# A change to a kernel

A Trainium2 kernel in Tile. Each change is traced through the code before it is run; then its result is given, and at the end why.

## The kernel

This version passes the check below.

~~~python
from contextlib import ExitStack
import numpy as np
import concourse.bass as bass
import concourse.tile as tile
from concourse import mybir
from concourse._compat import with_exitstack
F32 = mybir.dt.float32
U8 = mybir.dt.uint8
AF = mybir.ActivationFunctionType
ALU = mybir.AluOpType
AX = mybir.AxisListType
PSUM = bass.MemoryType.PSUM
P = 128
NT, FT = 8, 16
DI, DS, DC = 32, 16, 4
NQ = 4
NJ = DI * DS // P
DJ = DI // NJ
NG = 4
CG = P // NG
WIN = 8
ROWS = 4
NS = ROWS * P
BAND = 8
GN_EPS = 1e-5
BN_EPS = 1e-5
LN_MIN = 2.0**-6
def _constants(H):
    parts = {}
    neg = np.zeros((NJ, NQ, DJ, NQ, P), np.float32)
    red = np.zeros((P, NQ, NQ, DJ), np.float32)
    gsum = np.zeros((2, NQ, DS, 2, NJ, NQ, DJ), np.float32)
    for q in range(NQ):
        for e in range(DJ):
            neg[:, q, e, q, _state(e)] = -1.0
            red[_state(e), q, q, e] = 1.0
        for g in range(2):
            gsum[g, q, :, g, :, q, :] = 1.0
    parts["neg"] = neg.reshape(P, -1)
    parts["red"] = red.reshape(P, -1)
    parts["gsum"] = gsum.reshape(P, -1)
    parts["group"] = np.kron(np.eye(NG), np.full((CG, CG), 1.0 / CG)).astype(np.float32)
    parts["ident"] = np.eye(P, dtype=np.float32)
    parts["neghalf"] = np.full((P, CG), -0.5, np.float32)
    return _packed(parts)
def _state(e):
    return np.arange(DS) + P - DS if e == DJ - 1 else np.arange(DS) * (DJ - 1) + e
def _bilinear(n):
    m = n // WIN
    at = np.arange(n, dtype=np.float32) * np.float32((m - 1) / (n - 1))
    i0 = np.clip(np.floor(at).astype(np.int32), 0, m - 2)
    return i0, (at - i0.astype(np.float32)).astype(np.float32)
def _segments(n):
    i0, _ = _bilinear(n)
    return [(k, int(np.argmax(i0 == k)), int(np.argmax(i0 == k) + (i0 == k).sum())) for k in range(n // WIN - 1)]
def _upsampling(H):
    iy, fy = _bilinear(H)
    ix, fx = _bilinear(P)
    wx = np.zeros((P // WIN, P), np.float32)
    wx[ix, np.arange(P)] = 1.0 - fx
    wx[ix + 1, np.arange(P)] += fx
    up = np.zeros((2, 4, P // WIN, H // WIN, ROWS, P), np.float32)
    for h in range(H):
        y0, r = divmod(h, WIN)
        for y, f in ((iy[h], 1.0 - fy[h]), (iy[h] + 1, fy[h])):
            if f != 0:
                up[r // ROWS, y - y0 + 1, :, y0, r % ROWS] = f * wx
    return up.reshape(P, -1)
def _packed(parts):
    cols, at = {}, 0
    for name, a in parts.items():
        cols[name] = (at, at + a.shape[1])
        at += a.shape[1]
    return np.ascontiguousarray(np.concatenate(list(parts.values()), axis=1)), cols
def _mamba_layout(w):
    f32 = np.float32
    win, wcv, wx = w["in_proj_w"], w["conv1d_w"], w["x_proj_w"]
    def half(a):
        a = a.reshape(*a.shape[:-2], 2, NQ, NJ, DJ)
        return np.ascontiguousarray(np.swapaxes(a, -3, -2)).reshape(*a.shape[:-4], 2 * P)
    pin = np.zeros((P, NT, DI), f32)
    pcv = np.zeros((P, NT, DI), f32)
    pz = np.zeros((P, NT, DI), f32)
    for t in range(NT):
        pz[t * FT : (t + 1) * FT, t, :] = win[DI:, :].T
        for k in range(DC):
            s = t - (DC - 1) + k
            if s >= 0:
                pin[s * FT : (s + 1) * FT, t, :] = win[:DI, :].T
                pcv[s * FT : (s + 1) * FT, t, :] = wcv[:, 0, k][None, :]
    pdt1 = np.zeros((NJ, NQ, DJ, NJ, NQ, DJ), f32)
    pdt2 = np.zeros((NJ, NQ, DJ, NJ, NQ, DJ), f32)
    pb = np.zeros((NJ, NQ, DJ, NQ, DS), f32)
    pc = np.zeros((NJ, NQ, DJ, NQ, DS), f32)
    alog = np.zeros((NJ, NQ, DJ, NQ, P), f32)
    po = np.zeros((P, NT, DI), f32)
    by_d = wx.reshape(-1, NJ, DJ)
    for q in range(NQ):
        pdt1[:, q, :, :, q, :] = by_d[0][:, :, None, None]
        pdt2[:, q, :, :, q, :] = w["dt_proj_w"][:, 0].reshape(NJ, DJ)[None, None, :, :]
        pb[:, q, :, q, :] = by_d[1 : 1 + DS].transpose(1, 2, 0)
        pc[:, q, :, q, :] = by_d[1 + DS :].transpose(1, 2, 0)
        for e in range(DJ):
            alog[:, q, e, q, _state(e)] = w["A_log"].reshape(NJ, DJ, DS)[:, e, :]
    for t in range(NT):
        po[t * FT : (t + 1) * FT, t, :] = w["out_proj_w"]
    one = np.ones((NT, 1), f32)
    fold, fcols = _packed({"in": half(pin), "cv": half(pcv), "dt1": pdt1.reshape(P, P), "dt2": pdt2.reshape(P, P)})
    keep, kcols = _packed(
        {
            "z": half(pz),
            "xb": pb.reshape(P, -1),
            "xcm": pc.reshape(P, -1),
            "d": half(one * w["D"][None, :])[:P, None],
            "out": half(po).reshape(P, 2, P).transpose(2, 1, 0).reshape(P, -1),
            "conv_b": w["conv_b"][:, None],
            "conv1d_b": half(one * w["conv1d_b"][None, :])[:P, None],
            "dt_b": half(one * w["dt_proj_b"][None, :])[:P, None],
            "gn_w": w["gn_w"][:, None],
            "gn_b": w["gn_b"][:, None],
        }
    )
    return (
        {"conv": _conv_layout(w["conv_w"]), "fold": fold, "alog": alog.reshape(P, -1), "keep": keep},
        {"fold": fcols, "keep": kcols},
    )
def _conv_layout(w):
    return np.ascontiguousarray(w.transpose(1, 2, 3, 0).reshape(P, 9 * P))
def _load_band(nc, pool, src, r0, rows, H):
    xb = pool.tile([P, rows + 2, P + 2], F32, tag="band", name="band")
    lo, hi = max(r0 - 1, 0), min(r0 + rows + 1, H)
    nc.gpsimd.memset(xb[:, :, 0 : P + 2 : P + 1], 0.0)
    if lo == r0:
        nc.gpsimd.memset(xb[:, 0, :], 0.0)
    if hi == r0 + rows:
        nc.gpsimd.memset(xb[:, rows + 1, :], 0.0)
    nc.sync.dma_start(out=xb[:, lo - r0 + 1 : hi - r0 + 1, 1 : P + 1], in_=src[:, lo:hi, :])
    return xb
def _rstd(nc, pool, var, eps, tag):
    v = pool.tile([P, 1], F32, tag=tag + "v", name="rstd_v")
    r = pool.tile([P, 1], F32, tag=tag + "r", name="rstd_r")
    t = pool.tile([P, 1], F32, tag=tag + "t", name="rstd_t")
    nc.vector.tensor_scalar_add(v, var, eps)
    nc.scalar.activation(t, v, AF.Sqrt)
    nc.vector.reciprocal(r, t)
    nc.vector.tensor_tensor(t, r, r, ALU.mult)
    nc.vector.tensor_tensor(t, t, v, ALU.mult)
    nc.vector.tensor_scalar(t, t, -0.5, 1.5, ALU.mult, ALU.add)
    nc.vector.tensor_tensor(r, r, t, ALU.mult)
    return r
def _affine(nc, pool, mean, rstd, gamma, beta, tag):
    s = pool.tile([P, 1], F32, tag=tag + "s", name="aff_s")
    t = pool.tile([P, 1], F32, tag=tag + "b", name="aff_t")
    nc.vector.tensor_tensor(s, rstd, gamma, ALU.mult)
    nc.vector.tensor_tensor(t, mean, s, ALU.mult)
    nc.vector.tensor_tensor(t, beta, t, ALU.subtract)
    return s, t
def _layer_weights(nc, pool, dram, cols, con):
    kc = cols["keep"]
    conv = pool.tile([P, 9, P], F32, tag="conv", name="conv")
    nc.sync.dma_start(out=conv.rearrange("p a b -> p (a b)"), in_=dram["conv"])
    fold = pool.tile([P, cols["fold"]["dt2"][1]], F32, tag="fold", name="fold")
    nc.sync.dma_start(out=fold, in_=dram["fold"])
    keep = pool.tile([P, kc["gn_b"][1]], F32, tag="keep", name="keep")
    nc.sync.dma_start(out=keep, in_=dram["keep"])
    rep = pool.tile([P, NQ, P], F32, tag="rep", name="rep")
    nc.sync.dma_start(out=rep.rearrange("p a b -> p (a b)"), in_=dram["alog"])
    def f(name):
        a, b = cols["fold"][name]
        return fold[:, a:b]
    def k(name):
        a, b = kc[name]
        return keep[:, a:b]
    w_in = pool.tile([P, 2, P], F32, tag="w_in", name="w_in")
    nc.vector.tensor_tensor(w_in.rearrange("p a b -> p (a b)"), f("in"), f("cv"), ALU.mult)
    w_dt = pool.tile([P, P], F32, tag="w_dt", name="w_dt")
    nc.vector.tensor_tensor(w_dt, f("dt1"), f("dt2"), ALU.mult)
    flat = rep.rearrange("p a b -> p (a b)")
    nc.scalar.activation(flat, flat, AF.Exp)
    nc.vector.tensor_tensor(flat, flat, con["neg"], ALU.mult)
    return {
        "conv": conv,
        "in": w_in,
        "z": k("z").rearrange("p (a b) -> p a b", a=2),
        "dt": w_dt,
        "rep": rep,
        "xb": k("xb"),
        "xcm": k("xcm"),
        "d": k("d"),
        "out": k("out").rearrange("p (a b) -> p a b", a=2),
        "conv_b": k("conv_b"),
        "conv1d_b": k("conv1d_b"),
        "dt_b": k("dt_b"),
        "gn_w": k("gn_w"),
        "gn_b": k("gn_b"),
    }
SPAN = NT - 1
BAND_AT = -22.0
CONV_AT = (-12.75, -12.7, -11.6, -11.5, -11.35, -11.25, -11.2, -11.05, -10.85)
TURN_AT = -10.5
IN_AT = (-10.0, -9.75, -9.65, -9.05)
SILU_AT = -8.52
BC_AT = (-8.25, -7.45)
DT_AT = (-7.85, -6.7)
SOFTPLUS_AT = -5.62
PROD_AT = -6.85
OWN_AT = (-6.3, -5.8)
U_AT, OWN_U_AT = -5.0, -4.3
STORE_AT = -4.15
LOAD_AT, INJECT_AT = -3.7, -1.8
REP_AT = -1.2
SUM_AT = 0.35
D_AT = (1.25, 4.2)
V_AT = (3.79, 7.39)
OUT_AT, STATS_AT, KEEP_AT = 7.9, 12.5, 13.85
def _mamba(tc, src, w, con, dst, scratch, stats, H):
    nc = tc.nc
    ctx = ExitStack()
    bandp = ctx.enter_context(tc.tile_pool(name="bandp", bufs=2))
    seq = ctx.enter_context(tc.tile_pool(name="seq", bufs=2))
    tmp = ctx.enter_context(tc.tile_pool(name="tmp", bufs=2))
    st = ctx.enter_context(tc.tile_pool(name="st", bufs=1))
    ps_set = ctx.enter_context(tc.tile_pool(name="ps_set", bufs=3, space=PSUM))
    ps_y = ctx.enter_context(tc.tile_pool(name="ps_y", bufs=1, space=PSUM))
    ps_one = ctx.enter_context(tc.tile_pool(name="ps_one", bufs=1, space=PSUM))
    red = con["red"].rearrange("p (q d) -> p q d", q=NQ)
    gsum = con["gsum"].rearrange("p (g d) -> p g d", g=2)
    ntile = H // ROWS
    live = {}
    bands = {}
    def one():
        return ps_one.tile([P, NS], F32, tag="one", name="one")
    def band(k):
        b, r0 = divmod(k * ROWS, H)
        bands[k * ROWS // BAND] = _load_band(nc, bandp, src[b], r0, BAND, H)
    def conv(k, tap):
        if tap == 0:
            live[k] = {"py": one(), "band": bands[k * ROWS // BAND]}
        xb, py = live[k]["band"], live[k]["py"]
        r = (k * ROWS) % BAND
        kh, kw = divmod(tap, 3)
        nc.tensor.matmul(
            py.rearrange("p (r w) -> p r w", r=ROWS),
            lhsT=w["conv"][:, tap, :],
            rhs=xb[:, r + kh : r + kh + ROWS, kw : kw + P],
            start=(tap == 0),
            stop=(tap == 8),
        )
        if tap == 8:
            yc = live[k]["yc"] = tmp.tile([P, NS], F32, tag="yc", name="yc")
            nc.scalar.activation(yc, py, AF.Identity, bias=w["conv_b"])
    def turn(k):
        s = live[k]
        p = one()
        for r in range(ROWS):
            nc.tensor.transpose(p[:, r * P : (r + 1) * P], s["yc"][:, r * P : (r + 1) * P], con["ident"])
        s["y"] = tmp.tile([P, NS], F32, tag="y", name="y")
        nc.scalar.copy(s["y"], p)
    def project(k, i, g):
        s = live[k]
        if (i, g) == (0, 0):
            s["xc"] = seq.tile([P, 2, NS], F32, tag="xc", name="xc")
            s["zs"] = seq.tile([P, 2, NS], F32, tag="zs", name="zs", bufs=3)
        p = one()
        nc.tensor.matmul(p, lhsT=w[("in", "z")[i]][:, g, :], rhs=s["y"], start=True, stop=True)
        if i == 0:
            nc.scalar.activation(s["xc"][:, g, :], p, AF.Identity, bias=w["conv1d_b"])
        else:
            nc.scalar.copy(s["zs"][:, g, :], p)
    def silu(k):
        for name in ("xc", "zs"):
            nc.scalar.activation(live[k][name], live[k][name], AF.Silu)
    def step(k, g):
        s = live[k]
        if g == 0:
            s["dt"] = seq.tile([P, 2, NS], F32, tag="dt", name="dt")
        p = one()
        nc.tensor.matmul(p, lhsT=w["dt"], rhs=s["xc"][:, g, :], start=True, stop=True)
        nc.scalar.activation(s["dt"][:, g, :], p, AF.Identity, bias=w["dt_b"])
    def softplus(k):
        nc.scalar.activation(live[k]["dt"], live[k]["dt"], AF.Softplus)
    def scaled(k):
        s = live[k]
        u = s["u"] = seq.tile([P, 2, NS], F32, tag="u", name="u")
        nc.gpsimd.tensor_tensor(u, s["dt"], s["xc"], ALU.mult)
    def store(k):
        s = live[k]
        su = s["su"] = scratch.tile([NT, DJ, NJ, NS], F32, tag="su", name="su")
        for g in range(2):
            for j in range(NJ):
                nc.sync.dma_start(
                    out=su[g * NQ : (g + 1) * NQ, :, j, :].rearrange("q e s -> (q e) s"),
                    in_=s["u"][j * NQ * DJ : (j + 1) * NQ * DJ, g, :],
                )
        sb = s["sb"] = scratch.tile([NT - 1, DS, 2, NS], F32, tag="sb", name="sb")
        for i, at in enumerate((0, DS)):
            nc.sync.dma_start(
                out=sb[:, :, i].rearrange("t n s -> (t n) s"), in_=s["bc"][at : at + P - DS, i, :]
            )
    def inout(k, i):
        s = live[k]
        if i == 0:
            s["bc"] = tmp.tile([P, 2, NS], F32, tag="bc", name="bc")
        p = one()
        for g in range(2):
            nc.tensor.matmul(
                p[g * NQ * DS : (g + 1) * NQ * DS, :],
                lhsT=w[("xb", "xcm")[i]],
                rhs=s["xc"][:, g, :],
                start=True,
                stop=True,
            )
        nc.scalar.copy(s["bc"][:, i, :], p)
    def product(k):
        s = live[k]
        s["prod"] = tmp.tile([P, NS], F32, tag="prod", name="prod")
        nc.gpsimd.tensor_tensor(s["prod"], s["bc"][:, 0, :], s["bc"][:, 1, :], ALU.mult)
    def own(k, g):
        s = live[k]
        if g == 0:
            s["t1"] = seq.tile([P, 2, NS], F32, tag="t1", name="t1")
        p = one()
        nc.tensor.matmul(p, lhsT=gsum[:, g, :], rhs=s["prod"], start=True, stop=True)
        nc.scalar.copy(s["t1"][:, g, :], p)
    def own_u(k):
        s = live[k]
        nc.gpsimd.tensor_tensor(s["t1"], s["t1"], s["u"], ALU.mult)
        nc.scalar.activation(s["xc"], s["xc"], AF.Copy, scale=w["d"])
        nc.gpsimd.tensor_tensor(s["t1"], s["t1"], s["xc"], ALU.add)
    def load(k, t):
        s = live[k]
        n = P - DS
        ur = s["ur", t] = st.tile([P, NJ, NS], F32, tag="ur", name="ur", bufs=3)
        u = s["su"][t]
        nc.sync.dma_start(out=ur[:n], in_=u[: DJ - 1].unsqueeze(0).to_broadcast([DS, DJ - 1, NJ, NS]))
        nc.sync.dma_start(out=ur[n:], in_=u[DJ - 1].unsqueeze(0).to_broadcast([DS, NJ, NS]))
        m = s["bc", t] = st.tile([P, 2, NS], F32, tag="bcr", name="bcr", bufs=5)
        b = s["sb"][t]
        nc.sync.dma_start(out=m[:n], in_=b.unsqueeze(1).to_broadcast([DS, DJ - 1, 2, NS]))
        nc.sync.dma_start(out=m[n:], in_=b)
    def inject(k, t):
        s = live[k]
        b = s["h", t] = st.tile([P, NJ, NS], F32, tag="h", name="h", bufs=4)
        nc.gpsimd.tensor_tensor(b, s["ur", t], s["bc", t][:, 0].unsqueeze(1).to_broadcast([P, NJ, NS]), ALU.mult)
    def decay(k, t):
        s = live[k]
        g, q = divmod(t, NQ)
        a = s["a", t] = [ps_set.tile([P, 2, NS], F32, tag="set", name="set") for _ in range(2)]
        for j in range(NJ):
            r = slice(j * NQ * DJ, (j + 1) * NQ * DJ)
            nc.tensor.matmul(
                a[j // 2][:, j % 2, :],
                lhsT=w["rep"][r, q, :],
                rhs=s["dt"][r, g, :],
                start=True,
                stop=True,
                tile_position=(r.start, 0),
            )
        for x in a:
            nc.scalar.activation(x, x, AF.Exp)
    def token(k, t, jp):
        s = live[k]
        if jp == 0:
            s["r", t] = st.tile([P, NJ, NS], F32, tag="r", name="r", bufs=2)
        pt = s["a", t][jp]
        js = slice(2 * jp, 2 * jp + 2)
        nc.vector.tensor_tensor(pt, pt, s["h", t - 1][:, js, :], ALU.mult)
        nc.vector.tensor_tensor(
            s["r", t][:, js, :], pt, s["bc", t - 1][:, 1].unsqueeze(1).to_broadcast([P, 2, NS]), ALU.mult
        )
        if t < NT - 1:
            nc.vector.tensor_tensor(s["h", t][:, js, :], pt, s["h", t][:, js, :], ALU.add)
    def through(k, g):
        s = live[k]
        s["ys", g] = ps_y.tile([P, NS], F32, tag="ys", name="ys")
        nc.tensor.matmul(s["ys", g], lhsT=con["ident"], rhs=s["t1"][:, g, :], start=True, stop=False)
    def gather(k, t):
        s = live[k]
        g, q = divmod(t, NQ)
        r = s.pop(("r", t))
        for j in range(NJ):
            a = j * NQ * DJ
            nc.tensor.matmul(
                s["ys", g][a : a + NQ * DJ, :],
                lhsT=red[:, q, :],
                rhs=r[:, j, :],
                start=False,
                stop=(q == NQ - 1),
                tile_position=(0, a),
            )
    def gate(k, g):
        s = live[k]
        v = s["v", g] = seq.tile([P, NS], F32, tag=f"v{g}", name="v")
        nc.vector.tensor_tensor(v, s["ys", g], s["zs"][:, g, :], ALU.mult)
    def out(k):
        s = live[k]
        po = ps_y.tile([P, NS], F32, tag="ys", name="po")
        for r in range(ROWS):
            for g in range(2):
                nc.tensor.matmul(
                    po[:, r * P : (r + 1) * P],
                    lhsT=s["v", g][:, r * P : (r + 1) * P],
                    rhs=w["out"][:, g, :],
                    start=(g == 0),
                    stop=(g == 1),
                )
        o = s["o"] = tmp.tile([P, NS], F32, tag="o", name="o")
        nc.scalar.copy(o, po)
    def spread(k):
        nc.vector.bn_stats(stats[:, k // ntile, k % ntile, :], live[k]["o"])
    def keep(k):
        b, r0 = divmod(k * ROWS, H)
        nc.sync.dma_start(
            out=dst[b][:, r0 : r0 + ROWS, :].rearrange("p r w -> p (r w)"), in_=live.pop(k)["o"]
        )
    todo = []
    def put(k, at, f, *args):
        todo.append((k * SPAN + at, len(todo), f, (k, *args)))
    for k in range(len(src) * ntile):
        if k * ROWS % BAND == 0:
            put(k, BAND_AT, band)
        for tap in range(9):
            put(k, CONV_AT[tap], conv, tap)
        put(k, TURN_AT, turn)
        for n in range(4):
            put(k, IN_AT[n], project, *divmod(n, 2))
        put(k, SILU_AT, silu)
        for i in range(2):
            put(k, BC_AT[i], inout, i)
        for g in range(2):
            put(k, DT_AT[g], step, g)
        put(k, SOFTPLUS_AT, softplus)
        put(k, PROD_AT, product)
        put(k, U_AT, scaled)
        for g in range(2):
            put(k, OWN_AT[g], own, g)
        put(k, OWN_U_AT, own_u)
        put(k, STORE_AT, store)
        for t in range(NT - 1):
            put(k, LOAD_AT + t, load, t)
            put(k, INJECT_AT + t, inject, t)
        for t in range(1, NT):
            put(k, REP_AT + t, decay, t)
            for jp in range(2):
                put(k, t - 1 + jp / 2, token, t, jp)
            put(k, SUM_AT + t, gather, t)
        for g in range(2):
            put(k, D_AT[g], through, g)
            put(k, V_AT[g], gate, g)
        put(k, OUT_AT, out)
        put(k, STATS_AT, spread)
        put(k, KEEP_AT, keep)
    E = mybir.EngineType
    with tc.manual_schedule(engines={E.PE, E.Activation, E.DVE, E.Pool, E.SP}):
        for _, _, f, args in sorted(todo, key=lambda x: x[:2]):
            f(*args)
    ctx.close()
def _norm(nc, sp, pp, w, con, stats, b):
    mv = sp.tile([P, 2], F32, tag=f"mv{b}", name="mv")
    nc.vector.bn_aggr(mv, stats[:, b].rearrange("p a b -> p (a b)"))
    pm = pp.tile([P, 1], F32, tag="one", name="pm")
    nc.tensor.matmul(pm, lhsT=con["group"], rhs=mv[:, 0:1], start=True, stop=True)
    mean = sp.tile([P, 1], F32, tag=f"mean{b}", name="mean")
    nc.vector.tensor_copy(mean, pm)
    dev = sp.tile([P, 1], F32, tag=f"dev{b}", name="dev")
    nc.vector.tensor_tensor(dev, mv[:, 0:1], mean, ALU.subtract)
    nc.vector.tensor_tensor(dev, dev, dev, ALU.mult)
    nc.vector.tensor_tensor(dev, dev, mv[:, 1:2], ALU.add)
    pv = pp.tile([P, 1], F32, tag="one", name="pv")
    nc.tensor.matmul(pv, lhsT=con["group"], rhs=dev, start=True, stop=True)
    rstd = _rstd(nc, sp, pv, GN_EPS, f"gn{b}")
    return _affine(nc, sp, mean, rstd, w["gn_w"], w["gn_b"], f"gn{b}")
def _gates(tc, src, w, con, y, stats, wm, b1, up, dst, H):
    nc = tc.nc
    B = len(src)
    nh, nw = H // WIN, P // WIN
    npair = nw // 2
    with tc.tile_pool(name="dg", bufs=2) as dp, tc.tile_pool(name="dg1", bufs=1) as sp, tc.tile_pool(
        name="ps_t", bufs=2, space=PSUM
    ) as pst, tc.tile_pool(name="ps_g", bufs=1, space=PSUM) as psg:
        norm = [_norm(nc, sp, psg, w, con, stats, b) for b in range(B)]
        weights = sp.tile([P, nh, ROWS * P], F32, tag="up", name="up")
        nc.sync.dma_start(out=weights.rearrange("p y n -> p (y n)"), in_=up)
        hidden = []
        for b in range(B):
            h = sp.tile([CG, nh + 3, nw], F32, tag=f"hid{b}", name="hid")
            nc.gpsimd.memset(h, 0.0)
            hidden.append(h)
        order = [(b, y0) for b in range(B) for y0 in range(nh)]
        live = {at: {} for at in order}
        def by_row(a, windows=True):
            if windows:
                return a.rearrange("p x r w -> p r x w")
            return a.rearrange("p r (x w) -> p r x w", x=nw)
        def load(b, y0):
            s = live[b, y0]
            rows = slice(y0 * WIN, (y0 + 1) * WIN)
            s["g"] = dp.tile([P, WIN, P], F32, tag="g", name="g", bufs=4)
            nc.sync.dma_start(out=s["g"], in_=y[b][:, rows, :])
            s["xr"] = dp.tile([P, WIN, P], F32, tag="xr", name="xr", bufs=4)
            nc.sync.dma_start(out=s["xr"], in_=src[b][:, rows, :])
        def residual(b, y0):
            s = live[b, y0]
            g, xr = s.pop("g"), s.pop("xr")
            nc.scalar.activation(g, g, AF.Silu, bias=norm[b][1], scale=norm[b][0])
            s["x"] = dp.tile([P, nw, WIN, WIN], F32, tag="x1", name="x1", bufs=14)
            nc.gpsimd.tensor_tensor(by_row(s["x"]), by_row(xr, False), by_row(g, False), ALU.add)
        def turn(b, y0):
            s = live[b, y0]
            x = s["x"].rearrange("p x r w -> p (x r w)")
            pt = pst.tile([P, npair, P], F32, tag="pt", name="pt")
            for k in range(npair):
                nc.tensor.transpose(pt[:, k, :], x[:, k * P : (k + 1) * P], con["ident"])
            s["xt"] = dp.tile([P, npair, P], F32, tag="xt", name="xt")
            nc.vector.tensor_copy(s["xt"], pt)
            s["xq"] = dp.tile([P, npair, P], F32, tag="xq", name="xq")
            nc.scalar.activation(s["xq"], pt, AF.Square)
            sq = dp.tile([P, nw, WIN * WIN], F32, tag="sq", name="sq")
            nc.scalar.activation(sq.rearrange("p x r -> p (x r)"), x, AF.Square)
            s["nsq"] = dp.tile([P, nw], F32, tag="nsq", name="nsq")
            nc.vector.tensor_reduce(s["nsq"], sq, AX.X, ALU.add)
            nc.vector.tensor_scalar_mul(s["nsq"], s["nsq"], -0.5)
        def density(b, y0):
            s = live[b, y0]
            xt, xq, nsq = s.pop("xt"), s.pop("xq"), s.pop("nsq")
            pg = psg.tile([P, 2, 512], F32, tag="pg", name="pg")
            tiles = [(a, a * P // 2, g * CG) for g in range(NG) for a in range(2)]
            for a, pa, c0 in tiles:
                nc.tensor.matmul(
                    pg[c0 : c0 + CG, a, : npair * CG],
                    lhsT=con["neghalf"][pa : pa + P // 2, :],
                    rhs=xq[pa : pa + P // 2, :, c0 : c0 + CG],
                    start=True,
                    stop=False,
                )
            for k in range(npair):
                for a, pa, c0 in tiles:
                    xg = xt[pa : pa + P // 2, k, c0 : c0 + CG]
                    nc.tensor.matmul(
                        pg[c0 : c0 + CG, a, k * CG : (k + 1) * CG],
                        lhsT=xg,
                        rhs=xg,
                        start=False,
                        stop=(k == npair - 1),
                    )
            kk = s["kk"] = dp.tile([P, 2, npair, CG], F32, tag="kk", name="kk", bufs=3)
            nc.vector.tensor_tensor(
                kk,
                pg[:, :, : npair * CG].rearrange("p a (k d) -> p a k d", k=npair),
                nsq.rearrange("p (k a) -> p a k", a=2).unsqueeze(3).to_broadcast([P, 2, npair, CG]),
                ALU.add,
            )
            nc.gpsimd.tensor_scalar_min(kk, kk, 0.0)
            nc.scalar.activation(kk, kk, AF.Exp)
        def total(b, y0):
            s = live[b, y0]
            s["den"] = dp.tile([P, 2, npair], F32, tag="den", name="den")
            nc.vector.tensor_reduce(s["den"], s.pop("kk"), AX.X, ALU.add)
        def hide(b, y0):
            p = psg.tile([CG, nw], F32, tag="one", name="ph")
            nc.tensor.matmul(
                p, lhsT=wm["w1"], rhs=live[b, y0].pop("den").rearrange("p a k -> p k a"), start=True, stop=True
            )
            nc.scalar.activation(hidden[b][:, y0 + 1, :], p, AF.Relu, bias=b1, scale=1.0 / CG)
        def gate(b, y0):
            s = live[b, y0]
            p = psg.tile([P, P], F32, tag="one", name="pz")
            h = hidden[b][:, y0 : y0 + 4, :].rearrange("p y x -> p (y x)")
            for a in range(0, P, P // 2):
                nc.tensor.matmul(p[a : a + P // 2, :], lhsT=h, rhs=wm["w2"], start=True, stop=False)
                nc.tensor.matmul(p[a : a + P // 2, :], lhsT=wm["one"], rhs=wm["b2"], start=False, stop=True)
            s["e"] = dp.tile([P, P], F32, tag="e", name="e")
            nc.scalar.activation(s["e"], p, AF.Exp, scale=-1.0)
        def gain(b, y0):
            e = live[b, y0]["e"]
            nc.vector.tensor_scalar_add(e, e, 1.0)
            nc.vector.reciprocal(e, e)
            nc.vector.tensor_scalar_add(e, e, 0.5)
        def spread(b, y0):
            s = live[b, y0]
            pu = s["pu"] = pst.tile([P, 2 * ROWS, P], F32, tag="pt", name="pu")
            for n in range(2):
                q = slice(n * P // 2, (n + 1) * P // 2)
                nc.tensor.matmul(
                    pu[:, n * ROWS : (n + 1) * ROWS, :].rearrange("p r w -> p (r w)"),
                    lhsT=s["e"][q, :],
                    rhs=weights[q, y0, :],
                    start=True,
                    stop=True,
                )
        def apply(b, y0):
            s = live[b, y0]
            o = s["o"] = dp.tile([P, WIN, P], F32, tag="o", name="o")
            nc.vector.tensor_tensor(by_row(o, False), by_row(s["pu"], False), by_row(s["x"]), ALU.mult)
        def keep(b, y0):
            nc.sync.dma_start(out=dst[b][:, y0 * WIN : (y0 + 1) * WIN, :], in_=live.pop((b, y0))["o"])
        N = len(order)
        stages = ((0, turn), (1, density), (2, total), (3, hide), (5, gate), (6, gain), (6, spread), (7, apply), (7, keep))
        E = mybir.EngineType
        with tc.manual_schedule(engines={E.PE, E.Activation, E.DVE, E.Pool, E.SP}):
            for n in range(-6, N + 8):
                if n % 2 == 0:
                    for m in range(max(n + 4, 0), min(n + 6, N)):
                        load(*order[m])
                    for m in range(max(n + 2, 0), min(n + 4, N)):
                        residual(*order[m])
                for lag, stage in stages:
                    if 0 <= n - lag < N:
                        stage(*order[n - lag])
def _basic_block(tc, src, y, norm, x3, w1, w2, bn, out, B, H):
    nc = tc.nc
    pairs = BAND // 2
    with tc.tile_pool(name="bb", bufs=1) as cp, tc.tile_pool(name="bband", bufs=2) as bp, tc.tile_pool(
        name="ps_c", bufs=2, space=PSUM
    ) as pp:
        def combined():
            return bp.tile([P, 4, pairs, P + 2], F32, tag="comb", name="comb")
        bnc = cp.tile([P, 4], F32, tag="bnc", name="bnc")
        nc.sync.dma_start(out=bnc, in_=bn)
        ws = []
        for n, wd in enumerate((w1, w2)):
            room = [combined().rearrange("p a b c -> p (a b c)")[:, : 9 * P] for _ in range(2)]
            wt, sg = room
            nc.sync.dma_start(out=wt, in_=wd)
            nc.scalar.activation(sg, wt, AF.Sign)
            nc.vector.tensor_tensor(sg, sg, wt, ALU.subtract)
            nc.vector.tensor_tensor(wt, wt, sg, ALU.add)
            u = cp.tile([P, 4, 3, P], F32, tag=f"u{n}", name=f"u{n}")
            g = wt.rearrange("p (k t c) -> p k t c", k=3, t=3)
            half = sg.rearrange("p (k t c) -> p k t c", k=3, t=3)
            nc.vector.tensor_copy(u[:, 0:4:3], g[:, 0:3:2])
            nc.vector.tensor_tensor(half[:, 0], g[:, 0], g[:, 2], ALU.add)
            nc.vector.tensor_tensor(u[:, 1], half[:, 0], g[:, 1], ALU.add)
            nc.vector.tensor_tensor(u[:, 2], half[:, 0], g[:, 1], ALU.subtract)
            nc.vector.tensor_scalar_mul(u[:, 1:3], u[:, 1:3], 0.5)
            ws.append(u)
        Y = cp.tile([P, B, H, P], F32, tag="Y", name="Y")
        def combine(xb):
            v = combined()
            d = [xb[:, k : k + BAND - 1 : 2, :] for k in range(4)]
            nc.gpsimd.tensor_tensor(v[:, 0], d[0], d[2], ALU.subtract)
            nc.vector.tensor_tensor(v[:, 1], d[1], d[2], ALU.add)
            nc.vector.tensor_tensor(v[:, 2], d[2], d[1], ALU.subtract)
            nc.gpsimd.tensor_tensor(v[:, 3], d[1], d[3], ALU.subtract)
            return v
        def conv(u, v, b, r0, stats):
            m = pp.tile([P, 4, pairs, P], F32, tag="m", name="m")
            for i in (1, 2, 0, 3):
                for kw in range(3):
                    nc.tensor.matmul(
                        m[:, i],
                        lhsT=u[:, i, kw, :],
                        rhs=v[:, i, :, kw : kw + P],
                        start=(kw == 0),
                        stop=(kw == 2),
                    )
            m1 = bp.tile([P, pairs, P], F32, tag="m1", name="m1")
            nc.scalar.copy(m1, m[:, 1])
            rows = Y[:, b, r0 : r0 + BAND, :]
            y0, y1 = rows[:, 0:BAND:2, :], rows[:, 1:BAND:2, :]
            nc.vector.tensor_tensor(y0, m1, m[:, 2], ALU.add)
            nc.vector.tensor_tensor(y1, m1, m[:, 2], ALU.subtract)
            nc.vector.tensor_tensor(y0, y0, m[:, 0], ALU.add)
            nc.vector.tensor_tensor(y1, y1, m[:, 3], ALU.subtract)
            for n in range(BAND // ROWS):
                nc.vector.bn_stats(
                    stats[:, (b * H + r0) // ROWS + n, :],
                    rows[:, n * ROWS : (n + 1) * ROWS, :].rearrange("p r w -> p (r w)"),
                )
        def affine(stats, n):
            mv = cp.tile([P, 2], F32, tag=f"mv{n}", name="mv")
            nc.vector.bn_aggr(mv, stats.rearrange("p a b -> p (a b)"))
            rstd = _rstd(nc, cp, mv[:, 1:2], BN_EPS, f"bn{n}")
            return _affine(nc, cp, mv[:, 0:1], rstd, bnc[:, 2 * n : 2 * n + 1], bnc[:, 2 * n + 1 : 2 * n + 2], f"bn{n}")
        def rest():
            return bp.tile([P, BAND + 2, P], F32, tag="xs", name="xs", bufs=3)
        bands = [(b, r0) for b in range(B) for r0 in range(0, H, BAND)]
        def convolve(u, band, n):
            stats = cp.tile([P, B * H // ROWS, 6], F32, tag="st", name="st")
            v = combine(band(*bands[0]))
            for k, at in enumerate(bands):
                ahead = combine(band(*bands[k + 1])) if k + 1 < len(bands) else None
                conv(u, v, *at, stats)
                v = ahead
            return affine(stats, n)
        def first(b, r0):
            xb = _load_band(nc, bp, y[b], r0, BAND, H)
            lo, hi = max(r0 - 1, 0), min(r0 + BAND + 1, H)
            xs = rest()[:, : hi - lo, :]
            nc.sync.dma_start(out=xs, in_=src[b][:, lo:hi, :])
            x = xb[:, lo - r0 + 1 : hi - r0 + 1, 1 : P + 1]
            nc.scalar.activation(x, x, AF.Silu, bias=norm[b][1], scale=norm[b][0])
            nc.gpsimd.tensor_tensor(x, x, xs, ALU.add)
            nc.scalar.dma_start(out=x3[b][:, r0 : r0 + BAND, :], in_=xb[:, 1 : BAND + 1, 1 : P + 1])
            return xb
        s1, t1 = convolve(ws[0], first, 0)
        last = {}
        def second(b, r0):
            hb = bp.tile([P, BAND + 2, P + 2], F32, tag="band", name="hband")
            nc.gpsimd.memset(hb[:, :, 0 : P + 2 : P + 1], 0.0)
            if r0 == 0:
                nc.gpsimd.memset(hb[:, 0, :], 0.0)
                top = 1
            else:
                nc.gpsimd.tensor_copy(hb[:, 0:2, 1 : P + 1], last[b][:, BAND : BAND + 2, 1 : P + 1])
                top = 2
            end = BAND + 2
            if r0 + BAND == H:
                end -= 1
                nc.gpsimd.memset(hb[:, end, :], 0.0)
            nc.scalar.activation(
                hb[:, top:end, 1 : P + 1], Y[:, b, r0 + top - 1 : r0 + end - 1, :], AF.Relu, bias=t1, scale=s1
            )
            last[b] = hb
            return hb
        s2, t2 = convolve(ws[1], second, 1)
        for b, r0 in bands:
            xr = rest()[:, :BAND, :]
            nc.sync.dma_start(out=xr, in_=x3[b][:, r0 : r0 + BAND, :])
            nc.vector.scalar_tensor_tensor(xr, Y[:, b, r0 : r0 + BAND, :], s2, xr, ALU.mult, ALU.add)
            nc.scalar.activation(xr, xr, AF.Relu, bias=t2)
            nc.scalar.dma_start(out=out[b, :, r0 : r0 + BAND, :], in_=xr)
@with_exitstack
def _program(ctx, tc, d, cols, out):
    nc = tc.nc
    B, _, H, _ = d["x"].shape
    dram = ctx.enter_context(tc.tile_pool(name="dram", bufs=1, space=bass.MemoryType.DRAM))
    x2 = [dram.tile([P, H, P], F32, tag=f"x2_{b}", name=f"x2_{b}") for b in range(B)]
    x3 = [dram.tile([P, H, P], F32, tag=f"x3_{b}", name=f"x3_{b}") for b in range(B)]
    scratch = ctx.enter_context(tc.tile_pool(name="scratch", bufs=3, space=bass.MemoryType.DRAM))
    npool = ctx.enter_context(tc.tile_pool(name="norm", bufs=1))
    with tc.tile_pool(name="const", bufs=1) as cp, tc.tile_pool(name="wts", bufs=1) as wp:
        cc = cols["const"]
        ct = cp.tile([P, cc["neghalf"][1]], F32, tag="ct", name="ct")
        nc.sync.dma_start(out=ct, in_=d["const"])
        con = {k: ct[:, a:b] for k, (a, b) in cc.items()}
        w1 = cp.tile([P, CG], F32, tag="w1", name="w1")
        nc.sync.dma_start(out=w1, in_=d["w1t"])
        w2 = cp.tile([CG, 2 * P + P // 2], F32, tag="w2", name="w2")
        nc.sync.dma_start(out=w2, in_=d["w2b"])
        b1 = cp.tile([CG, 1], F32, tag="b1", name="b1")
        nc.sync.dma_start(out=b1, in_=d["b1"])
        wm = {"w1": w1, "w2": w2[:, :P], "b2": w2[:, P : 2 * P], "one": w2[:, 2 * P :]}
        y = [dram.tile([P, H, P], F32, tag=f"y_{b}", name=f"y_{b}") for b in range(B)]
        def layer(src, n):
            w = _layer_weights(nc, wp, {k: d[f"L{n}_{k}"] for k in ("conv", "fold", "alog", "keep")}, cols[n], con)
            stats = wp.tile([P, B, H // ROWS, 6], F32, tag="stats", name="stats")
            _mamba(tc, src, w, con, y, scratch, stats, H)
            return w, stats
        x = [d["x"][b] for b in range(B)]
        w, stats = layer(x, 0)
        _gates(tc, x, w, con, y, stats, wm, b1, d["up"], x2, H)
        w, stats = layer(x2, 2)
        with tc.tile_pool(name="ps_n", bufs=1, space=PSUM) as pp:
            norm = [_norm(nc, npool, pp, w, con, stats, b) for b in range(B)]
    _basic_block(tc, x2, y, norm, x3, d["L3_w1"], d["L3_w2"], d["L3_bn"], out, B, H)
def _host_layout(inputs):
    x = np.ascontiguousarray(inputs["x"])
    dev, cols = {"x": x}, {}
    dev["const"], cols["const"] = _constants(x.shape[2])
    for n in (0, 2):
        pre = f"L{n}_conv_"
        arrays, cols[n] = _mamba_layout({k[len(pre) :]: np.asarray(v) for k, v in inputs.items() if k.startswith(pre)})
        dev.update({f"L{n}_{k}": v for k, v in arrays.items()})
    dev["w1t"] = np.ascontiguousarray(np.asarray(inputs["L1_conv_w1"]).T)
    w2b = np.zeros((CG, 2 * P + P // 2), np.float32)
    w2b[:, :P] = np.asarray(inputs["L1_conv_w2"]).T
    w2b[0, P : 2 * P] = np.asarray(inputs["L1_conv_b2"])
    w2b[:, 2 * P :] = 1.0
    dev["w2b"] = w2b
    dev["b1"] = np.ascontiguousarray(np.asarray(inputs["L1_conv_b1"])[:, None])
    dev["up"] = _upsampling(x.shape[2])
    for k in ("w1", "w2"):
        dev[f"L3_{k}"] = _conv_layout(np.asarray(inputs[f"L3_conv_{k}"]))
    dev["L3_bn"] = np.ascontiguousarray(
        np.stack([np.asarray(inputs[f"L3_conv_{k}"]) for k in ("gamma1", "beta1", "gamma2", "beta2")], axis=1)
    )
    return dev, cols
def kernel(**inputs):
    import concourse.bacc as _bacc
    from concourse.bass_utils import run_bass_kernel_spmd as _run
    dev, cols = _host_layout(inputs)
    nc = _bacc.Bacc("TRN2", target_bir_lowering=False, num_devices=1)
    arrays, aps = {}, {}
    for name, a in dev.items():
        arrays[f"in_{name}_dram"] = a
        aps[name] = nc.dram_tensor(f"in_{name}_dram", a.shape, mybir.dt.from_np(a.dtype), kind="ExternalInput").ap()
    out = nc.dram_tensor("out_0_dram", dev["x"].shape, F32, kind="ExternalOutput").ap()
    with tile.TileContext(nc) as tc:
        _program(tc, aps, cols, out)
    r = _run(nc, [arrays], core_ids=[0])
    return r.results[0]["out_0_dram"]
~~~

## The check

Each version is built for the chip and then run in the instruction-level simulator with its race detector on. The run must end, and the outputs must be finite and agree with the reference within bounds. A version can fail by a data race, a semaphore race, a deadlock, NaN or inf, wrong values, a read of memory that it has not written, or a refusal by the build. The simulator fills memory that was never written with NaN and refuses most reads of bytes that still belong to an earlier tile. Tile gives a tile its slot at its first write; tiles of one tag take their slots in the order in which the code first writes them, while other ready work may be reordered; a deadlock over slots is found when the kernel is built. The race detector takes semaphore waits and drains, with what follows from them, as order. Queue order serves between TensorE's matmuls and transposes, except in the row-tile case below; on another engine it does not order a compute instruction's write after an earlier compute instruction's read, whatever the distance. It also counts as data races, when nothing orders them, two engines on one PSUM bank and 32-partition quadrant, reads included; two matmuls from different row tiles of one tiling mode into one bank and quadrant; and two Pool instructions in which different Q7 cores both read or both write the same 16 partitions, the cores being counted from each operand's start partition. A wait on an engine's compute instruction covers its earlier compute instructions. Most reads of SBUF or PSUM bytes last written under another tensor's name are refused, padding included.

## Change 1, to the kernel above

~~~diff
--- before.py
+++ after.py
@@ -478,7 +478,7 @@
     with tc.tile_pool(name="dg", bufs=2) as dp, tc.tile_pool(name="dg1", bufs=1) as sp, tc.tile_pool(
         name="ps_t", bufs=2, space=PSUM
     ) as pst, tc.tile_pool(name="ps_g", bufs=1, space=PSUM) as psg:
-        norm = [_norm(nc, sp, psg, w, con, stats, b) for b in range(B)]
+        norm = {}
         weights = sp.tile([P, nh, ROWS * P], F32, tag="up", name="up")
         nc.sync.dma_start(out=weights.rearrange("p y n -> p (y n)"), in_=up)
         hidden = []
@@ -503,7 +503,7 @@
             s = live[b, y0]
             g, xr = s.pop("g"), s.pop("xr")
             nc.scalar.activation(g, g, AF.Silu, bias=norm[b][1], scale=norm[b][0])
-            s["x"] = dp.tile([P, nw, WIN, WIN], F32, tag="x1", name="x1", bufs=14)
+            s["x"] = dp.tile([P, nw, WIN, WIN], F32, tag="x1", name="x1", bufs=15)
             nc.gpsimd.tensor_tensor(by_row(s["x"]), by_row(xr, False), by_row(g, False), ALU.add)
         def turn(b, y0):
             s = live[b, y0]
@@ -515,15 +515,17 @@
             nc.vector.tensor_copy(s["xt"], pt)
             s["xq"] = dp.tile([P, npair, P], F32, tag="xq", name="xq")
             nc.scalar.activation(s["xq"], pt, AF.Square)
-            sq = dp.tile([P, nw, WIN * WIN], F32, tag="sq", name="sq")
-            nc.scalar.activation(sq.rearrange("p x r -> p (x r)"), x, AF.Square)
-            s["nsq"] = dp.tile([P, nw], F32, tag="nsq", name="nsq")
-            nc.vector.tensor_reduce(s["nsq"], sq, AX.X, ALU.add)
+            s["sq"] = dp.tile([P, nw, WIN * WIN], F32, tag="sq", name="sq")
+            nc.scalar.activation(s["sq"].rearrange("p x r -> p (x r)"), x, AF.Square)
+        def norms(b, y0):
+            s = live[b, y0]
+            s["nsq"] = dp.tile([P, nw], F32, tag="nsq", name="nsq", bufs=3)
+            nc.vector.tensor_reduce(s["nsq"], s.pop("sq"), AX.X, ALU.add)
             nc.vector.tensor_scalar_mul(s["nsq"], s["nsq"], -0.5)
-        def density(b, y0):
-            s = live[b, y0]
-            xt, xq, nsq = s.pop("xt"), s.pop("xq"), s.pop("nsq")
-            pg = psg.tile([P, 2, 512], F32, tag="pg", name="pg")
+        def gram(b, y0):
+            s = live[b, y0]
+            xt, xq = s.pop("xt"), s.pop("xq")
+            pg = s["pg"] = psg.tile([P, 2, 512], F32, tag="pg", name="pg")
             tiles = [(a, a * P // 2, g * CG) for g in range(NG) for a in range(2)]
             for a, pa, c0 in tiles:
                 nc.tensor.matmul(
@@ -543,6 +545,9 @@
                         start=False,
                         stop=(k == npair - 1),
                     )
+        def distance(b, y0):
+            s = live[b, y0]
+            pg, nsq = s.pop("pg"), s.pop("nsq")
             kk = s["kk"] = dp.tile([P, 2, npair, CG], F32, tag="kk", name="kk", bufs=3)
             nc.vector.tensor_tensor(
                 kk,
@@ -551,26 +556,32 @@
                 ALU.add,
             )
             nc.gpsimd.tensor_scalar_min(kk, kk, 0.0)
+        def density(b, y0):
+            kk = live[b, y0]["kk"]
             nc.scalar.activation(kk, kk, AF.Exp)
         def total(b, y0):
             s = live[b, y0]
             s["den"] = dp.tile([P, 2, npair], F32, tag="den", name="den")
             nc.vector.tensor_reduce(s["den"], s.pop("kk"), AX.X, ALU.add)
         def hide(b, y0):
-            p = psg.tile([CG, nw], F32, tag="one", name="ph")
+            s = live[b, y0]
+            s["ph"] = psg.tile([CG, nw], F32, tag="one", name="ph")
             nc.tensor.matmul(
-                p, lhsT=wm["w1"], rhs=live[b, y0].pop("den").rearrange("p a k -> p k a"), start=True, stop=True
+                s["ph"], lhsT=wm["w1"], rhs=s.pop("den").rearrange("p a k -> p k a"), start=True, stop=True
             )
-            nc.scalar.activation(hidden[b][:, y0 + 1, :], p, AF.Relu, bias=b1, scale=1.0 / CG)
+        def hide_relu(b, y0):
+            nc.scalar.activation(hidden[b][:, y0 + 1, :], live[b, y0].pop("ph"), AF.Relu, bias=b1, scale=1.0 / CG)
         def gate(b, y0):
             s = live[b, y0]
-            p = psg.tile([P, P], F32, tag="one", name="pz")
+            p = s["pz"] = psg.tile([P, P], F32, tag="two", name="pz")
             h = hidden[b][:, y0 : y0 + 4, :].rearrange("p y x -> p (y x)")
             for a in range(0, P, P // 2):
                 nc.tensor.matmul(p[a : a + P // 2, :], lhsT=h, rhs=wm["w2"], start=True, stop=False)
                 nc.tensor.matmul(p[a : a + P // 2, :], lhsT=wm["one"], rhs=wm["b2"], start=False, stop=True)
+        def gate_exp(b, y0):
+            s = live[b, y0]
             s["e"] = dp.tile([P, P], F32, tag="e", name="e")
-            nc.scalar.activation(s["e"], p, AF.Exp, scale=-1.0)
+            nc.scalar.activation(s["e"], s.pop("pz"), AF.Exp, scale=-1.0)
         def gain(b, y0):
             e = live[b, y0]["e"]
             nc.vector.tensor_scalar_add(e, e, 1.0)
@@ -595,16 +606,34 @@
         def keep(b, y0):
             nc.sync.dma_start(out=dst[b][:, y0 * WIN : (y0 + 1) * WIN, :], in_=live.pop((b, y0))["o"])
         N = len(order)
-        stages = ((0, turn), (1, density), (2, total), (3, hide), (5, gate), (6, gain), (6, spread), (7, apply), (7, keep))
+        stages = (
+            (3, density),
+            (6, hide_relu),
+            (8, gate_exp),
+            (1, norms),
+            (2, distance),
+            (0, turn),
+            (4, total),
+            (9, gain),
+            (10, apply),
+            (10, keep),
+            (1, gram),
+            (7, gate),
+            (5, hide),
+            (9, spread),
+        )
         E = mybir.EngineType
         with tc.manual_schedule(engines={E.PE, E.Activation, E.DVE, E.Pool, E.SP}):
-            for n in range(-6, N + 8):
+            for n in range(-6, N + 11):
                 if n % 2 == 0:
                     for m in range(max(n + 4, 0), min(n + 6, N)):
                         load(*order[m])
                     for m in range(max(n + 2, 0), min(n + 4, N)):
                         residual(*order[m])
                 for lag, stage in stages:
+                    if stage is gram and 0 <= n + 6 < N and order[n + 6][1] == 0:
+                        b = order[n + 6][0]
+                        norm[b] = _norm(nc, sp, psg, w, con, stats, b)
                     if 0 <= n - lag < N:
                         stage(*order[n - lag])
 def _basic_block(tc, src, y, norm, x3, w1, w2, bn, out, B, H):
~~~

### Trace

1. Inventory, in diff order.
 - `norm` becomes a dict, filled inside the scheduled loop by `_norm` (PSUM tag "one", SBUF tags `mv{b}`, `mean{b}`, `dev{b}`, `gn{b}…`).
 - x1 goes from 14 to 15 slots.
 - `turn` keeps `sq` in `live`; the new `norms` reduces it into `nsq` (3 slots).
 - `density` splits into `gram` (PE, PSUM "pg"), `distance` (DVE and Pool, `kk`) and `density` (ACT).
 - `hide` splits into `hide` and `hide_relu`.
 - `gate` moves to the new PSUM tag "two", and `gate_exp` reads it.
 - The lag table is new, the loop runs to N+11, and the norm trigger sits before `gram`.

2. Norm timing. The trigger `if stage is gram and 0 <= n + 6 < N and order[n + 6][1] == 0` lies outside the lag test, so it fires at n=-6 for b=0. `residual` on order[0] runs at n=-2, where m covers 0 and 1. For b=1 the trigger fires at n=nh-6. The first residual of that image runs at n=nh-2, or nh-3 for odd nh. `norm[b]` therefore always exists before its reader. The loop-local `b` is not a free name in any stage function, since each takes `b` as a parameter.

3. PSUM space. `pt` is 8*128*4 = 4096 B, so 2 banks times 2 slots give 4. `pg` is 2, "one" is 1 and "two" is 1. The total is 8 banks, which the Trainium skill's PSUM page gives as the whole memory. The mamba PSUM pools are closed by `ctx.close()`, and `ps_n` opens later. It fits exactly.

4. Does tag "one" (one slot) lock up? At trip n the list runs `hide_relu` (index n-6, reading the `ph` that `hide` made at n-1), then `_norm` (pm, pv) before `gram`, then `hide` (index n-5). The previous `ph` has its last reader before pm's first write. pm is read by `tensor_copy(mean, pm)` before pv is written, and pv is read in `_rstd` before the next `hide`. Every wait points backward in code order, so no cycle forms.

5. Tags "two" and "pg". `gate` at n writes index n-7; `gate_exp` at n+1 reads index n-7 and stands ahead of `gate`. `gram` at n writes index n-1; `distance` at n+1 reads it ahead of `gram`. One slot each is enough.

6. Tag "pt", two slots. `turn(n)` takes A and its readers are inside `turn`. `spread` at n takes a slot, say B, for index n-9. `turn` at n+1 takes A again, `apply` at n+1 (lag 10) reads B, then `spread` at n+1 takes a free slot. The readers of each slot precede its next writer.

7. SBUF rotations for an index i.
 - xt, xq: written at i, read by `gram` at i+1, rewritten at i+2.
 - sq: `norms` at i+1 reads it, ahead of that trip's `turn`.
 - nsq: written i+1, read i+2, at most 2 live of 3.
 - kk: written i+2, exp at i+3, `total` at i+4. The `distance` of that trip comes before `total`, so 3 are live of 3; the next writer at i+5 follows.
 - den: `total` i+4, `hide` i+5, 2 live of 2.
 - e: `gate_exp` i+8, `gain` then `spread` i+9, 2 live of 2.
 - x1: at even n the residuals write n+2 and n+3 while index n-10 is not yet applied, so n-10..n+3 is 14 live of 15.

8. SBUF space grows by one x1 tile (4 KiB) and one small nsq. With nh=16 the pools sum to roughly 190 KiB against about 208 KiB usable. H is not printed, but the growth is small.

9. Suspicion: does `gate` read `hidden` too early? `h = hidden[b][:, y0 : y0 + 4, :]` takes rows y0..y0+3, and `hide_relu` of y writes row y+1. Row y0+3 comes from y0+2. At trip n, `gate` handles index n-7, so that row belongs to index n-5. `hide_relu` at n handles only n-6; row y0+3 is written at n+1. The old table had lags 3 and 5, so the row was ready then. Now it holds the zero of `nc.gpsimd.memset(h, 0.0)`.

10. Does that zero reach the output? p, e and `gain` on row offset 3 are finite. `spread` multiplies them by `weights`, built by `up[r // ROWS, y - y0 + 1, :, y0, r % ROWS] = f * wx` with y = iy[h] or iy[h]+1. For h = 8*y0+r with r≤7, at = h(m-1)/(8m-1) is below (y0+1)(8m-8)/(8m-1), hence below y0+1. So iy ≤ y0 and the greatest offset is (y0+1)-y0+1 = 2. Numerically, m=16, y0=3, r=7 gives at=31*15/127=3.66, so offsets 1 and 2. On the last row `_bilinear` clips to m-2, giving iy+1=m-1, offset 1. Offset 3 always has zero weight, so finite times zero contributes nothing.

11. The rows that count are offsets 0..2, needing indices up to n-6. `(6, hide_relu)` stands second in the list, before `(7, gate)`. At n=7, index 0 needs hidden of 0 and 1; index 1 is relu'd at n=7. Across an image edge, y0=nh-1 needs nothing past its own row.

12. The new write-after-read: ACT writes row y0+3 at n+1 after PE read it at n. Tile records such accesses and adds the semaphore wait, since both touch the same `hidden` tile. A manual order fixes the sequence; it does not remove tracked dependencies, as `_mamba` relies on the same tracking throughout.

13. Row tiles and banks. `gram` writes bank a only from row half pa=a*64, and `spread` writes bank n from half n. `gate` has K=32 at partition 0 for all four matmuls. Its two column halves cover different quadrants, so a `start` in one leaves the other's bits alone under the zero-region rule of the Trainium skill's PSUM page. Pool operands still start at partition 0.

14. Ends. The last index N-1 reaches `keep` (lag 10) at n=N+9, within a range ending at N+10. `live.pop` in `keep` follows `apply` in the same trip. `gain` precedes `spread` at lag 9, and `pg`, `nsq`, `ph`, `pz` and `sq` are each popped once after being set.

15. Weighing. The riskiest new access is `gate` reading a hidden row one trip before its relu; the index `y - y0 + 1`, at most 2, closes it with zero weights. Slots, banks and order all balance. The forecast is that this version passes.

Verdict before the run: it passes the check (chance of passing: 88 in 100).

### Result

The version passed the check. It also gave the right result on a Trainium2 chip.

## Why change 1 passed

A near version deadlocked:

~~~text
DeadlockException: Deadlock detected!
Tile keep_22551 (needed by I-22552, InstDMACopy from kernel.py::165) is waiting for a slot of tag 'keep' (without tag= or offset=, a tile's tag is its name) of pool 'wts' (bufs=1); all of that tag's slots are held by keep_86.
Tile pm_20089 (needed by I-20090, InstMatmult from kernel.py::462) is waiting for a slot of tag 'one' of pool 'ps_g' (bufs=1); all of that tag's slots are held by ph_20074.
If the tiles on a line above must be live at the same time, raise bufs= for their tag or give some of them another tag.
  line 818, in kernel: with tile.TileContext(nc) as tc:
~~~

From that version to this one:

~~~diff
--- before.py
+++ after.py
@@ -630,9 +630,9 @@
                         load(*order[m])
                     for m in range(max(n + 2, 0), min(n + 4, N)):
-                        b = order[m][0]
-                        if b not in norm:
-                            norm[b] = _norm(nc, sp, psg, w, con, stats, b)
                         residual(*order[m])
                 for lag, stage in stages:
+                    if stage is gram and 0 <= n + 6 < N and order[n + 6][1] == 0:
+                        b = order[n + 6][0]
+                        norm[b] = _norm(nc, sp, psg, w, con, stats, b)
                     if 0 <= n - lag < N:
                         stage(*order[n - lag])
~~~

The delicate place is the PSUM tag "one", which has one slot in `ps_g`. The change leaves `ph` alive from `hide` (lag 5) in one trip until `hide_relu` (lag 6) in the next, and `_norm` needs the same slot for `pm` and `pv`.

Here `_norm` is called under `if stage is gram and 0 <= n + 6 < N and order[n + 6][1] == 0:`. By then `(6, hide_relu)`, second in the list, has read the old `ph`, and `(5, hide)` has not yet made the next one. So every reader that frees the slot stands earlier in the code. The trigger also fires before the first `residual` that reads `norm[b]`.

The near version called `_norm` in front of `residual`, ahead of the stage loop. For the second image, the previous trip's `ph` then still waited for its `hide_relu`, which comes later in the manual order. The message says so: `pm_20089` waits for tag 'one', held by `ph_20074`. The `keep_22551` line is likely a consequence: the next layer's weights wait for `keep_86`, whose `gn_w` and `gn_b` the stuck `_norm` still has to read.

The rule comes from the stated build check and the message: a tile gets its slot at its first write, in code order within a tag.

The trace in hindsight. The forecast was right. Step 4 decided it: `hide_relu`, then `_norm`, then `hide` share the one slot of tag "one" in turn. Step 2 placed the trigger early enough. Recounted: 4 + 2 + 1 + 1 = 8 banks; 14 of 15 x1 slots live; row offset at most 2, so the unfilled row `gate` reads has zero weight.

Step 8 assumes nh=16, since H is not printed, and step 12 rests partly on how `manual_schedule` treats tracked dependencies, which is not described. The pass settles that this version fits and that the checker found no fault in that order; the chip run separately gave the right result.

To carry over. When a one-slot PSUM tile is made to live across trips of a manually ordered loop, check every other user of its tag, including a helper that runs only once per image: writing each after the earlier tile's last reader in code order avoids this deadlock.
